# Adaptive layer-norm gated feed-forward block with split F16 matrix products

A Trainium2 kernel in Tile, and a series of changes to it. Each change is traced through the code, then its result is given.

The kernel handles 2048 tokens in eight units of `TU` = 256 token columns for each of two batch entries, and runs each unit through a Silu-gated feed-forward layer after adaptive normalization. The operands of the gate, up and down products are each scaled by a power of two and split into a high and a low F16 part, and three part products accumulate in PSUM under the tags "X", "Y" and "Z". Unit 0 also prepares the weights in its `later_tick` calls and stores them to DRAM tiles such as `dwd`, while later units build combined gate and up weights into `dq` and stream them through `Feed`. The buffers `rot`, `hbt`, `mix` and `H` are each used for several purposes in turn, so a later use is correct only where it is written after the last read of the earlier one. The generators `side` and `nxt` prepare the following unit between the matmuls, and the framework derives the semaphores from the order in which overlapping accesses are written.

## The inputs

The reference program's inputs, by name, type and shape:

~~~text
L0_attn_x: float32 [2, 2048, 1024]
L0_ffn_W_gate: float32 [2752, 1024]
L0_ffn_W_up: float32 [2752, 1024]
L0_ffn_W_down: float32 [1024, 2752]
L0_c: float32 [2, 1024]
L0_wmod: float32 [1024, 6144]
~~~

## The kernel

This version passes the check below. Parts that the changes do not touch are left out, as marked.

~~~python
from contextlib import ExitStack, contextmanager
import concourse.bass as bass
import concourse.tile as tile
from concourse import bass_isa, mybir
from concourse._compat import with_exitstack
F32 = mybir.dt.float32
F16 = mybir.dt.float16
I32 = mybir.dt.int32
AF = mybir.ActivationFunctionType
ALU = mybir.AluOpType
AX = mybir.AxisListType
PSUM = bass.MemoryType.PSUM
DRAM = bass.MemoryType.DRAM
P = 128
D = 1024
KB = D // P
NTOK = 2048
NCH = NTOK // P
FF = 2752
NF = FF // P
FT = FF - NF * P
NP = NF // 2
KD = 20
KH = KD // 2
TU = 256
NU = NTOK // TU
EPS = 1e-5
KSC = 4096.0
BF16 = mybir.dt.bfloat16
DN_STEPS = (("X", 1), ("Z", 5), ("Y", 6), ("X", 2), ("Y", 7), ("Z", 3), ("Y", 4))
LAST = ((0, 0, 0), (0, 0, 1), (0, 1, 0), (1, 0, 0), (1, 1, 0))
G_STEPS = (
# ... lines 33 to 59 left out
G_LEFT = (
# ... lines 61 to 74 left out
G_RIGHT = (
# ... lines 76 to 85 left out
G_OPERAND = (0, 1, 2, 3, 4, 5, 6, 7, 8, 9, 10, 11, 12, 13, 14, 15, 16, 17, 18, 19, 6, 5, 20, 21, 22, 23)
G_PLAIN = (9, 24, 16, 19, 23, 25, 26, 4)
G_ROWS = ((0, 0), (1, 1), (1, 0), (0, 1))
G_PIECES = (3, 7, 12, 17, 18, 22, 25)
PARTS = ((0, 0), (0, 1), (1, 0))
@with_exitstack
def adaln_kernel(ctx, tc, x, xT, wgp, wg20, wgl, wd, wd20, wd21, wmod, cT, out, nunits=NU):
    nc = tc.nc
    V, S, G, T, Q = nc.vector, nc.scalar, nc.gpsimd, nc.tensor, nc.sync
    const = ctx.enter_context(tc.tile_pool(name="const", bufs=1))
    small = ctx.enter_context(tc.tile_pool(name="small", bufs=2))
    tmp = ctx.enter_context(tc.tile_pool(name="tmp", bufs=2))
    evp = ctx.enter_context(tc.tile_pool(name="evp", bufs=2))
    wp = ctx.enter_context(tc.tile_pool(name="wp", bufs=5))
    dr = ctx.enter_context(tc.tile_pool(name="dr", bufs=1, space=DRAM))
    ps = ctx.enter_context(tc.tile_pool(name="ps", bufs=2, space=PSUM))
    def ct(shape, name, dt=F32):
        return const.tile(shape, dt, tag=name, name=name)
    big = ct([P, 3, KB * 2 * TU], "big")
    hbt = ct([P, 8 * 4 * TU], "hbt")
    H = ct([P, NF + 1, 2, TU], "H")
    rot = ct([P, 2 * KH * TU], "rot")
    mix = ct([P, 4 * D + 3 * 2 * TU], "mix")
    wt = mix[:, 0:2 * D].bitcast(F16).rearrange("p (a b c d) -> p a b c d", a=2, b=2, c=KB)
    hp = mix[:, 2 * D:3 * D].bitcast(F16).rearrange("p (a b c) -> p a b c", a=2, b=2)
    bct = ct([P, 2, 2, TU], "bct")
    rot16 = rot.bitcast(F16).rearrange("p (s h k c) -> p s h k c", s=2, h=2, k=KH)
    zt = big[:, 2].rearrange("p (k n c) -> p k n c", k=KB, n=2)
    made = [x[1] for x in G_RIGHT if x[0] == "e"]
    hb16 = hbt.bitcast(F16).rearrange("p (o h k c) -> p o h k c", o=16, h=2, k=2)
    rb16 = rot.bitcast(F16).rearrange("p (o h k c) -> p o h k c", o=10, h=2, k=2)
    hk16 = H[:, KD].rearrange("p n c -> p (n c)").bitcast(F16).rearrange("p (h k c) -> p h k c", h=2, k=2)
    homes = [hb16[:, i] for i in range(16)] + [rb16[:, i] for i in (5, 6, 7, 8, 9, 0, 1, 2, 3, 4)] + [hk16]
    def right_of(o):
        return homes[made.index(o)]
    def plain_of(k, n):
        return right_of(G_PLAIN[2 * k + n])
    def place(i):
        return mix[:, 3 * D + i * 2 * TU:3 * D + (i + 1) * 2 * TU]
    flat = lambda t: t.rearrange("p a b -> p (a b)")
    def xtile(u):
        return big[:, u % 2].rearrange("p (k n c) -> p k n c", k=KB, n=2)
    ident = ct([P, P], "ident")
    index = tmp.tile([P, P], F32, tag="acc", name="index", bufs=1)
# ... lines 130 to 134 left out
    at_p = ps.tile([P, 1], F32, tag="st", name="at_p")
# ... lines 136 to 146 left out
    def laid_out(col):
        pa = ps.tile([P, P], F32, tag="st", name="pa")
        T.matmul(pa, col.broadcast_to([P, P]), ident, start=True, stop=True)
        return pa
    def largest(pa):
        a = small.tile([P, 1], F32, tag="p2a", name="p2a")
        V.tensor_reduce(a, pa, AX.X, ALU.max)
        return a
    def bound(col):
        b = small.tile([P, 1], F32, tag="p2b", name="p2b")
        V.tensor_scalar(b, col, 1e-30, 1e38, ALU.max, ALU.min)
        return b
    def pow2_end(pa, s, inv):
        pow2_of(largest(pa), s, inv)
    def top(col):
        a = small.tile([P, 1], F32, tag="p2g", name="p2g", bufs=3)
        G.partition_all_reduce(a, col, P, bass_isa.ReduceOp.max)
        return a
    def pow2_of(a, s, inv):
        c = small.tile([P, 1], I32, tag="p2c", name="p2c")
# ... lines 167 to 169 left out
    def pow2_from_sumsq(col, s, inv):
        pow2_end(laid_out(bound(col)), s, inv)
    def sumsq(src, col):
        n = src.shape[-1] * (src.shape[-2] if src.ndim > 2 else 1)
        j = evp.tile([P, D], BF16, tag="junk", name="junk", bufs=1) if n <= D else mix[:, 4 * D:].bitcast(BF16)
# ... lines 175 to 179 left out
    def rsqrt(dst, v, shape, pool, tag):
        s = pool.tile(shape, F32, tag=tag, name=tag + "s")
# ... lines 182 to 193 left out
    def split(dst_hi, dst_lo, src, s, on_pool=False):
        high(dst_hi, src, s, on_pool)
        return V.scalar_tensor_tensor(dst_lo, src, s, dst_hi, ALU.mult, ALU.subtract)
    csT = ct([P, KB, 32], "csT")
    V.memset(csT, 0.0)
    craw = small.tile([P, KB, 2], F32, tag="craw", name="craw", bufs=1)
# ... lines 200 to 224 left out
    def mod_row(j, pm, E=S):
        row = evp.tile([P, 512], F32, tag="ev", name=f"row{j}", bufs=3)
        S.copy(row, pm) if E is S else E.tensor_copy(row, pm)
        return row
    def mod_turn(j, row, tag):
        pt = ps.tile([P, KB // 2, 2, 2], F32, tag=tag, name=f"pt{j}")
# ... lines 231 to 243 left out
    def mod_end(j, pm, tag):
        mod_put(j, mod_turn(j, mod_row(j, pm), tag))
    def mod_section(j, slots, tag):
        pm = ps.tile([P, 512], F32, tag=tag, name=f"pm{j}")
# ... lines 248 to 251 left out
    def gate(g):
        sg = small.tile([P, KB, 2], F32, tag="sg", name="sg")
        V.tensor_scalar(sg, g, 0.0, -0.5, ALU.is_ge, ALU.add)
        ab = small.tile([P, KB, 2], F32, tag="ab", name="ab")
# ... lines 256 to 260 left out
    stat = dr.tile([NU, 2, 2, TU], F32, tag="stat", name="stat")
    mods = {}
    NC = TU // P
    ENGINES = ("PE", "DVE", "Activation", "Pool")
    toks = ct([P, NU, 2, 2, NC], "toks")
    sums_ps = ps.tile([P, 512], F32, tag="Y", name="sums")
    z_first = [H[:, o:o + 4].rearrange("p (c a) n k -> p c (a n k)", c=2) for o in (12, 16)]
    def z_tiles(s):
        return x_tiles(s) if s else z_first
    def x_tiles(s):
        return [xnat[(2 * s + n) % len(xnat)] for n in range(2)]
    def x_load(s):
        for n in range(2):
            Q.dma_start(x_tiles(s)[n], x[n, s * TU:(s + 1) * TU, :].rearrange("(c p) e -> p c e", p=P))
    pzs = []
    TURNED = 5
# ... lines 277 to 279 left out
    def stats(s, n):
        if n == 0:
            st4s[s] = ps.tile([P, 3 * 2 * NC], F32, tag="X", name="st4")
        mv = st4s[s][:, 0:4 * NC].rearrange("p (n c t) -> p n c t", n=2, c=NC)
        for c in range(NC):
            st = small.tile([P, 2, 6], F32, tag="bst", name="bst")
# ... lines 286 to 288 left out
    def parts(s):
        mv = st4s[s][:, 0:4 * NC].rearrange("p (i t) -> p i t", t=2)
        return mv[:, :, 0], mv[:, :, 1], st4s[s][:, 4 * NC:]
    def root(s):
        mean, var, r = parts(s)
        S.activation(r, var, AF.Sqrt, bias=epst)
# ... lines 295 to 310 left out
    def stat_rows():
        n = NU * 4 * NC
        p16 = ps.tile([P, P], F32, tag="st", name="p16")
# ... lines 314 to 317 left out
    def x_turn(src, k):
        pz = ps.tile([P, 2, NC, P], F32, tag="Z", name="pz")
# ... lines 320 to 322 left out
        return pz
    def x_turned(dst, k, pz, E):
        d = dst[:, k].rearrange("p n (c t) -> p n c t", c=NC)
        S.copy(d, pz) if E is S else V.tensor_copy(d, pz)
    def add(s, i, g, src):
        for h in range(2):
            mark["sums", s] = T.matmul(sums_ps[32 * (g + h):32 * (g + h) + 32], pick[:, 2 - i:34 - i],
                                       src[:, h * 512:(h + 1) * 512], start=s == 0 and i == 0 and src is first_z[g // 2],
                                       stop=s == NU - 1, skip_group_check=True)
    first_z = [z_first[n][:, 0] for n in range(2)]
    def square(s, n, c):
        zq = wp.tile([P, 2 * KH * P], F16, tag="w", name="zq").bitcast(F32)[:, 0:D]
# ... lines 335 to 395 left out
    dgu = {(p, i): dr.tile([P, 2 * min(2, NF - 2 * p) * 4 * P], F16, tag=f"dgu{p}_{i}", name=f"dgu{p}_{i}")
           for p in range(NP + 1) for i in range(4)}
    NQ = NP // 2
    NL = 2 * 2 * 2 * P
    dq = {(q, j): dr.tile([P, 2 * NL], F16, tag=f"dq{q}_{j}", name=f"dq{q}_{j}") for q in range(NQ) for j in range(13)}
    s_q = ct([P, 2, NQ], "s_q")
    inv_q = ct([P, NQ], "inv_q")
    dgl = dr.tile([P, 2 * KB * P], F16, tag="dgl", name="dgl")
    dwd = {(m, i): dr.tile([P, 2 * KH * P], F16, tag=f"dwd{m}_{i}", name=f"dwd{m}_{i}")
           for m in range(4) for i in range(1, 8)}
    def wtile(n, name):
        return wp.tile([P, 2 * KH * P], F16, tag="w", name=name)[:, 0:n]
    def gu_src(p):
        return wgp[p] if p < NP else wg20
    PLAIN = {1: 0, 2: 1, 4: 3}
    def scale_of(sq, s, inv):
        c = small.tile([P, 1], F32, tag="sqc", name="sqc")
        V.tensor_reduce(c, sq, AX.X, ALU.max)
        pow2_from_sumsq(c, s, inv)
    def combine(q, i):
        a11, a12, a21, a22 = q
        if i == 6:
            V.tensor_tensor(a21, a11, a21, ALU.subtract)
            V.tensor_tensor(a22, a22, a21, ALU.subtract)
        if i == 5:
            V.tensor_tensor(a11, a22, a11, ALU.add)
        if i == 3:
            V.tensor_tensor(a12, a12, a22, ALU.subtract)
        return {3: a12, 5: a11, 6: a22, 7: a21}[i]
    class Pair:
        def __init__(self, p, slots, base=None):
# ... lines 427 to 429 left out
            self.sq = small.tile([P, 4 if base is None else 2], F32, tag="sqp", name="sqp", bufs=3)
            self.w = {}
        def load(self, blocks=(0, 2, 3, 1)):
            for i in blocks:
                mark["load"] = Q.dma_start(self.q[i], gu_src(self.p)[:, i])
        def sums(self, i):
            sumsq(self.q[i], self.sq[:, i:i + 1])
        def sums_of_two(self, i):
            sumsq(self.base[:, 2 * i * self.n:2 * (i + 1) * self.n], self.sq[:, i:i + 1])
        def scale_start(self):
            c = small.tile([P, 1], F32, tag="sqc", name="sqc")
            V.tensor_reduce(c, self.sq, AX.X, ALU.max)
            return bound(c)
        def scale_end(self, pa):
            pow2_end(pa, self.s, inv_gu[:, self.p:self.p + 1])
        def scale(self):
            self.scale_end(laid_out(self.scale_start()))
        def scale_of_top(self, a):
            pow2_of(a, self.s, inv_gu[:, self.p:self.p + 1])
        def inv(self):
            V.tensor_scalar(inv_f[:, self.p:self.p + 1], inv_gu[:, self.p:self.p + 1], mods["inv_h"], None, ALU.mult)
        def block(self, i):
            w = self.w[i] = wtile(2 * self.n, "wq")
            split(w[:, 0:self.n], w[:, self.n:], self.q[i], self.s, on_pool=i % 2 == 1 and self.p == 1)
            self.store(i, w)
        def high(self, i, on_pool):
# ... lines 456 to 460 left out
        def store(self, i, w):
            Q.dma_start(dgu[self.p, i], w)
    class Feed:
        def __init__(self, u):
            pairs_of = lambda p: [(dgu[p, i], 2 * min(2, NF - 2 * p) * 4 * P) for i in range(4)]
            self.items = [(dq[q, j], 2 * NL) for q in GROUPS[u] for j in range(13)]
            self.items += [x for p in as_is(u) for x in pairs_of(p)] + [(dgl, 2 * D)]
            self.w = []
            self.ahead()
        def ahead(self):
            while self.items and len(self.w) < AHEAD:
                src, n = self.items.pop(0)
                w = wtile(n, "wg")
                Q.dma_start(w, src)
                self.w.append(w)
        def take(self):
            w = self.w.pop(0)
            self.ahead()
            return w
    MADE = {1: (0, 1, 2), 2: (3,), 3: (4,)}
    GROUPS = {u: tuple(q for v in range(1, u) for q in MADE.get(v, ())) for u in range(NU)}
    def as_is(u):
        return [2 * q + i for q in range(NQ) if q not in GROUPS[u] for i in range(2)] + [NP]
    AHEAD = 4
    READY = 3
    def scales_of_groups():
        V.tensor_tensor(s_q[:, 0], s_gu[:, 0:NP:2], s_gu[:, 1:NP:2], ALU.min)
        V.tensor_single_scalar(s_q[:, 1], s_q[:, 0], -1.0, ALU.mult)
        V.tensor_tensor(inv_q, inv_f[:, 0:NP:2], inv_f[:, 1:NP:2], ALU.max)
    def build(groups):
        regions = [spare[:, i * D:(i + 1) * D] for i in range(4)] + [rot[:, i * D:(i + 1) * D] for i in range(4)]
        halves = lambda t: [t[:, i * 2 * TU:(i + 1) * 2 * TU].rearrange("p (f c) -> p f c", f=2) for i in range(2)]
        regs = [t.rearrange("p (f h c) -> p f h c", f=2, h=2)[:, :, h] for t in regions for h in range(2)]
        more = halves(rot[:, 4 * D:5 * D]) + halves(hpf)
        regs.append(more.pop(0))
        use = lambda x: [r for r in (x[1:3] + x[4:5] if x[0] == "o" else x[2:3]) if r != "t"]
        ends = {}
        for at, x in enumerate(G_LEFT):
            for r in use(x):
                if r < 16:
                    ends[r // 2] = at
        def load(q, i):
            pair, up = G_ROWS[i // 2]
            Q.dma_start(regions[i], gu_src(2 * q + pair)[:, 2 * up + i % 2])
        at_of = {r: i for i, (r, *_) in enumerate(G_STEPS)}
        starts = {}
        for at, x in enumerate(G_LEFT):
            for r in use(x):
                starts.setdefault(r // 2, at)
        for i in sorted(range(8), key=lambda i: starts[i]):
            load(groups[0], i)
        nt = ns = 0
        for q, nxt in zip(groups, groups[1:] + (None,)):
            last = None
            for at, x in enumerate(G_LEFT):
                reg = lambda r: last if r == "t" else regs[r]
                if x[0] == "o":
                    _, to, a, sign, b = x
                    if to == "t":
                        nt += 1
                        dst = more[nt % 3]
                    else:
                        dst = regs[to]
                    V.tensor_tensor(dst, reg(a), reg(b), ALU.add if sign == "+" else ALU.subtract)
                    if to == "t":
                        last = dst
                else:
                    _, r, src, sign = x
                    ns += 1
                    w = place(ns % 5).bitcast(F16).rearrange("p (h f c) -> p h f c", h=2, f=2)
                    s = s_q[:, int(sign < 0), q:q + 1]
                    split(w[:, 0], w[:, 1], reg(src), s)
                    j = at_of[r]
                    Q.dma_start(dq[q, j // 2][:, j % 2 * NL:(j % 2 + 1) * NL], w.rearrange("p h f c -> p (h f c)"))
                for i, e in ends.items():
                    if e == at and nxt is not None:
                        load(nxt, i)
                if x[0] == "e":
                    yield
    spare = hbt[:, KB * 2 * TU:]
    def four(base, n=D):
        return [base[:, i * n:(i + 1) * n] for i in range(4)]
    Hf = H.rearrange("p a n c -> p (a n c)")
    HT = 2 * TU
    PLACE = {2: spare, 3: mix[:, 0:4 * D], 4: Hf[:, 12 * HT:20 * HT], 5: mix[:, 0:4 * D], 6: Hf[:, 12 * HT:20 * HT],
             7: mix[:, 0:4 * D], 8: Hf[:, 14 * HT:22 * HT], 9: mix[:, 0:4 * D], 10: Hf[:, 18 * HT:22 * HT]}
    class Down:
        def __init__(self):
            n = self.n = KH * P
            self.q = [rot[:, i * n:(i + 1) * n] for i in range(4)]
            self.place = [spare[:, i * n:(i + 1) * n].bitcast(F16).rearrange("p (g h c) -> p g h c", g=2, h=2)
                          for i in range(3)]
            self.at, self.w = 0, {}
        def load(self, m, blocks):
            for i in blocks:
                Q.dma_start(self.q[i], wd[m][:, i])
        def sums(self, i):
            if i == 0:
                self.sq = small.tile([P, 2], F32, tag="sqd", name="sqd")
            sumsq(rot[:, 2 * i * self.n:2 * (i + 1) * self.n], self.sq[:, i:i + 1])
        def scale_start(self):
            c = small.tile([P, 1], F32, tag="sqc", name="sqc")
            V.tensor_reduce(c, self.sq, AX.X, ALU.max)
            return bound(c)
        def scale_of_top(self, m, a):
            pow2_of(a, s_wd, inv_wd[:, m:m + 1])
        def src(self, i):
            return self.q[{3: 1, 5: 0, 6: 3, 7: 2, **PLAIN}[i]].rearrange("p (g c) -> p g c", g=2)
        def highs(self, ids):
            for i in ids:
                self.w[i] = self.place[self.at % 3]
                self.at += 1
                high(self.w[i][:, :, 0], self.src(i), s_wd, False)
        def lows(self, m, ids):
            for i in ids:
                w = self.w.pop(i)
                V.scalar_tensor_tensor(w[:, :, 1], self.src(i), s_wd, w[:, :, 0], ALU.mult, ALU.subtract)
                Q.dma_start(dwd[m, i], w.rearrange("p g h c -> p (g h c)"))
    def prep_wd_last():
# ... lines 580 to 584 left out
        sq = small.tile([P, 2], F32, tag="sqt", name="sqt")
        for i, rr in enumerate((r, r1)):
            sumsq(rr, sq[:, i:i + 1])
        s = small.tile([P, 1], F32, tag="s_wl", name="s_wl", bufs=1)
# ... lines 589 to 596 left out
    class LeftOver:
        r = hpf
        def load(self):
            Q.dma_start(self.r, wgl)
        def sums(self):
            self.sq = small.tile([P, 1], F32, tag="sq1", name="sq1")
            sumsq(self.r, self.sq)
        def scale_start(self):
            return bound(self.sq)
        def high(self, a):
            s = self.s = small.tile([P, 1], F32, tag="swl", name="swl")
# ... lines 608 to 614 left out
    def mod_b_shift():
        mx = small.tile([P, 1], F32, tag="mx1", name="mx1", bufs=1)
# ... lines 617 to 619 left out
    def mod_b_start(mx1):
        mx = small.tile([P, 1], F32, tag="mx", name="mx")
# ... lines 622 to 624 left out
    def mod_b_end(pa):
        ma = largest(pa)
        pe = small.tile([P, 1], F32, tag="mpe", name="mpe")
        V.tensor_scalar(pe.bitcast(I32), ma.bitcast(I32), 0x7F800000, None, ALU.bitwise_and)
        r = small.tile([P, 1], F32, tag="p2r", name="p2r")
# ... lines 630 to 637 left out
    def prep(u):
        xt, z = xtile(u), zt
        def load(q):
            Q.dma_start(xt[:, q:q + 2].rearrange("p k n c -> p (k n c)"), xT[u][:, q * 2 * TU:(q + 2) * 2 * TU])
        load(0)
        Q.dma_start(bct, stat[u].partition_broadcast(P))
        E = V
# ... lines 645 to 654 left out
        new_acc = lambda: tmp.tile([P, 2 * TU], F32, tag="acc", name="acc", bufs=1)
        def total(acc, name):
            t = tmp.tile([P, 2 * TU], F32, tag="o", name=name, bufs=3)
            G.partition_all_reduce(t, acc, P, bass_isa.ReduceOp.add)
            S.activation(t, t, AF.Copy, scale=1.0 / D)
            return t
        acc = new_acc()
        for q in range(KB):
            o = tmp.tile([P, 2, TU], F32, tag="o", name="o", bufs=3)
# ... lines 664 to 674 left out
        for q in range(KB):
# ... lines 676 to 678 left out
            else:
                sq = tmp.tile([P, 2 * TU], F32, tag="o", name="sq", bufs=3)
# ... lines 681 to 685 left out
        r2 = tmp.tile([P, 2 * TU], F32, tag="r2", name="r2")
# ... lines 687 to 696 left out
    class Second:
# ... lines 698 to 701 left out
        def stat(self):
            Q.dma_start(bct, stat[1].partition_broadcast(P))
        def load(self, q):
            Q.dma_start(self.x[:, q:q + 2].rearrange("p k n c -> p (k n c)"), xT[1][:, q * 2 * TU:(q + 2) * 2 * TU])
        def z(self, ks):
# ... lines 707 to 710 left out
        def y_start(self, qs):
            for q in qs:
                o = self.o[q] = tmp.tile([P, 2, TU], F32, tag="o", name="o", bufs=3)
                for n in range(2):
                    S.activation(o[:, n], zt[:, q, 0], AF.Identity, scale=alpha[:, n, 0, q:q + 1], bias=beta[:, n, q:q + 1])
        def y_end(self, qs):
            for q in qs:
# ... lines 718 to 721 left out
                if q == 0:
                    self.acc = tmp.tile([P, 2 * TU], F32, tag="acc", name="acc", bufs=1)
                else:
                    V.tensor_tensor(self.acc, self.xf[:, 0] if q == 1 else self.acc, self.xf[:, q], ALU.add)
        def total(self, name):
            t = self.t = tmp.tile([P, 2 * TU], F32, tag="r2", name=name)
            G.partition_all_reduce(t, self.acc, P, bass_isa.ReduceOp.add)
        def mean(self):
            S.activation(self.t, self.t, AF.Copy, scale=1.0 / D)
# ... lines 731 to 733 left out
        def squares(self, qs):
            for q in qs:
                if q == 0:
                    sq = self.acc = tmp.tile([P, 2 * TU], F32, tag="acc", name="acc", bufs=1)
                else:
                    sq = self.o[q] = tmp.tile([P, 2 * TU], F32, tag="o", name="sq", bufs=3)
                S.activation(sq, self.zf[:, q], AF.Square)
        def add(self, qs):
            for q in qs:
                V.tensor_tensor(self.acc, self.acc, self.o.pop(q), ALU.add)
        def root(self):
            self.s = tmp.tile([P, 2 * TU], F32, tag="o", name="rs", bufs=3)
            S.activation(self.s, self.t, AF.Sqrt, bias=epst)
# ... lines 747 to 754 left out
            if i == 6:
                V.scalar_tensor_tensor(r, s, 1.5, r, ALU.add, ALU.mult)
        def rest(self):
            self.total("var")
            yield
            self.mean()
            self.root()
            self.r = tmp.tile([P, 2 * TU], F32, tag="r2", name="r2")
            yield
            for i in range(7):
                self.rsqrt(i)
                if i in (1, 3, 6):
                    yield
            for n in range(2):
                for q in range(KB):
                    V.scalar_tensor_tensor(zt[:, q, n], zt[:, q, n], mods["b1"][:, q, n:n + 1],
                                           self.r[:, n * TU:(n + 1) * TU], ALU.mult, ALU.mult)
                    S.activation(zt[:, q, n], zt[:, q, n], AF.Identity, bias=mods["sb"][:, q, n:n + 1])
                    if q % 2:
                        yield
    def first_y(between):
        x0 = xtile(0)
        nb = 2 * TU // P
        pm = ps.tile([P, P], F32, tag="st", name="pmean")
        out_tile = lambda: tmp.tile([P, 2, TU], F32, tag="o", name="o", bufs=3)
# ... lines 780 to 783 left out
        for q in range(KB):
# ... lines 785 to 787 left out
            else:
                po = ps.tile([P, 2, TU], F32, tag="XY"[q % 2], name="po")
# ... lines 790 to 799 left out
        mean = evp.tile([P, 512], F32, tag="ev", name="mean", bufs=3)[:, 0:P]
        V.tensor_copy(mean, pm)
        return spread(mean, "pm")
    def spread(rs, name):
        nb = 2 * TU // P
        pr = ps.tile([P, 2 * TU], F32, tag="st", name=name)
# ... lines 806 to 809 left out
    def first_dev(pm, between):
        nb = 2 * TU // P
        pv = ps.tile([P, P], F32, tag="st", name="pvar")
        for q in range(KB):
            V.tensor_tensor(zf0[:, q], xf0[:, q], pm, ALU.subtract)
            sq = (evp.tile([P, 2, TU], F32, tag="ev", name="sqe", bufs=3).rearrange("p n c -> p (n c)") if q % 2 else
                  tmp.tile([P, 2 * TU], F32, tag="o", name="sq", bufs=3))
# ... lines 817 to 839 left out
    def right_gu(u):
        regs = [zt[:, 2 * k:2 * k + 2, n] for k in range(4) for n in range(2)]
        if u > 1:
            regs.append(tmp.tile([P, 2 * TU], F32, tag="acc", name="reg", bufs=1).rearrange("p (k c) -> p k c", k=2))
        last = None
        for x in G_RIGHT:
# ... lines 846 to 848 left out
            if x[0] == "o":
                _, to, a, sign, b = x
                dst = (tmp.tile([P, 2 * TU], F32, tag="o", name="sum", bufs=3).rearrange("p (k c) -> p k c", k=2)
# ... lines 852 to 862 left out
    def gu_plain(p, tick, asq):
        nf = min(2, NF - 2 * p)
        inv = inv_f[:, p:p + 1]
        pt = {(m, f): ps.tile([P, 2, TU], F32, tag="XYZ"[(4 * p + 2 * m + f) % 3], name=f"g{m}{f}")
              for m in range(2) for f in range(nf)}
        for at, i in enumerate((0, 2, 1, 3) if p == 0 else range(4)):
# ... lines 869 to 877 left out
            if kh and m == 0:
                for f in range(nf):
                    pt["s", f] = evp.tile([P, 2, TU], F32, tag="ev", name="silp", bufs=3)
# ... lines 881 to 886 left out
    def gu_as_is(p, take, asq, tick):
        nf = min(2, NF - 2 * p)
        inv = inv_f[:, p:p + 1]
        pt = {(m, f): ps.tile([P, 2, TU], F32, tag="XYZ"[(4 * p + 2 * m + f) % 3], name=f"g{m}{f}")
              for m in range(2) for f in range(nf)}
        for i in range(4):
            m, kh = i // 2, i % 2
            w = take().rearrange("p (h f k c) -> p h f k c", h=2, f=nf, k=4)
            for f in range(nf):
                for k in range(4):
                    for j, (wa, ha) in enumerate(PARTS):
                        for n in range(2):
                            T.matmul(pt[m, f][:, n], w[:, wa, f, k], plain_of(2 * kh + k // 2, n)[:, ha, k % 2],
                                     start=kh == 0 and k == 0 and j == 0 and n == 0,
                                     stop=kh == 1 and k == 3 and j == 2, skip_group_check=True)
            if kh:
                for f in range(nf):
                    if m == 0:
                        sil = evp.tile([P, 2, TU], F32, tag="ev", name="silp", bufs=3)
                        mark["act"] = S.activation(sil, pt[m, f], AF.Silu, scale=inv)
                        pt["s", f] = sil
                    else:
                        mark["vec"] = V.scalar_tensor_tensor(H[:, 2 * p + f], pt[m, f], inv, pt["s", f], ALU.mult, ALU.mult)
            tick()
        sumsq(H[:, 2 * p:2 * p + nf].rearrange("p f n c -> p (f n c)"), asq[:, p:p + 1])
    def run_gen(g):
        return next(g, 0) != 0
    gbw = ct([P, KB, 2], "gbw")
    gbt = ct([P, KB, 2], "gbt")
    def gu_group(q, take, asq, tick):
        inv = inv_q[:, q:q + 1]
        acc = [ps.tile([P, 2, TU], F32, tag="XYZ"[i % 3], name=f"p{i}") for i in range(6)]
        e = [place(i).rearrange("p (f c) -> p f c", f=2) for i in range(5)]
        e.append(evp.tile([P, 2, TU], F32, tag="ev", name="e", bufs=3))
        for at, (r, a, first, reads) in enumerate(G_STEPS):
            if at % 2 == 0:
                w2 = take().rearrange("p (t h f k c) -> p t h f k c", t=2, h=2, f=2, k=2)
            w, right = w2[:, at % 2], right_of(G_OPERAND[r])
            for f in range(2):
                for k in range(2):
                    for j, (wa, ha) in enumerate(PARTS):
                        T.matmul(acc[a][:, f], w[:, wa, f, k], right[:, ha, k], start=first and f == 0 and k == 0 and j == 0,
                                 stop=k == 1 and j == 2, skip_group_check=True)
            for x in reads:
                if x[0] == "c":
                    mark["act"] = S.copy(e[x[1]], acc[a])
                elif x[0] == "s":
                    mark["act"] = S.activation(e[x[1]], e[x[1]], AF.Silu, scale=inv)
                elif x[0] == "h":
                    _, u, s, pair, n = x
                    p = 2 * q + pair
                    mark["vec"] = V.scalar_tensor_tensor(H[:, 2 * p:2 * p + 2, n], e[u], inv, e[s], ALU.mult, ALU.mult)
                else:
                    sign, src, dst = x
                    in0, in1 = (acc[a], e[src]) if sign == "r" else (e[src], acc[a])
                    mark["vec"] = V.tensor_tensor(e[dst], in0, in1, ALU.add if sign == "+" else ALU.subtract)
            tick(at)
        for p in (2 * q, 2 * q + 1):
            sumsq(H[:, 2 * p:2 * p + 2].rearrange("p f n c -> p (f n c)"), asq[:, p:p + 1])
    def gu_left_over(u, w, asq, between=lambda: None):
        pl = ps.tile([P, 2, TU], F32, tag="X", name="pl")
        w = w.rearrange("p (h k c) -> p h k c", h=2, k=KB)
        for n in range(2 if u else 1):
            for k in range(KB):
                for j, (wa, ha) in enumerate(PARTS):
                    T.matmul(pl[:, n] if u else pl.rearrange("p n c -> p (n c)"), w[:, wa, k],
                             plain_of(k // 2, n)[:, ha, k % 2] if u else hb0[:, ha, k], start=n == 0 and k == 0 and j == 0,
                             stop=k == KB - 1 and j == 2, skip_group_check=True)
        between()
        inv = inv_f[:, NP + 1:NP + 2]
        sl = place(0).rearrange("p (n c) -> p n c", n=2)
        up = evp.tile([P, 2, TU], F32, tag="ev", name="up", bufs=3)
        S.activation(sl[0:FT], pl[0:FT], AF.Silu, scale=inv[0:FT])
        S.activation(up[0:FT], pl[FT:P], AF.Copy, scale=inv[FT:P])
        V.memset(asq[:, NP + 1:NP + 2], 0.0)
        V.tensor_tensor(H[0:FT, NF], up[0:FT], sl[0:FT], ALU.mult)
        sumsq(H[0:FT, NF].rearrange("p n c -> p (n c)"), asq[0:FT, NP + 1:NP + 2])
    def unit(u, side, nxt):
        xt = xtile(u)
        asq = small.tile([P, NP + 2], F32, tag="asq", name="asq")
        sc = [small.tile([P, 1], F32, tag=f"sA{i}", name=f"sA{i}") for i in range(2)]
        iv = [small.tile([P, 1], F32, tag=f"iA{i}", name=f"iA{i}") for i in range(2)]
        def close_scale(i, lo, hi):
            c = small.tile([P, 1], F32, tag="cm", name="cm")
            V.tensor_reduce(c, asq[:, lo:hi], AX.X, ALU.max)
            pow2_from_sumsq(c, sc[i], iv[i])
        hq = {(i, n): H[:, KH * i:KH * (i + 1), n] for i in range(2) for n in range(2)}
        b11, b12, b21, b22 = hq[0, 0], hq[0, 1], hq[1, 0], hq[1, 1]
        CH = ((0, 4), (4, 7), (7, 10))
        def right_dn(si):
            i = DN_STEPS[si][1]
            dst = rot16[:, si % 2]
            for lo, hi in CH:
                c = lambda t: t[:, lo:hi]
                if i == 5:
                    V.tensor_tensor(c(b11), c(b12), c(b11), ALU.subtract)
                if i == 6:
                    V.tensor_tensor(c(b11), c(b22), c(b11), ALU.subtract)
                if i == 7:
                    V.tensor_tensor(c(b12), c(b22), c(b12), ALU.subtract)
                if i == 4:
                    V.tensor_tensor(c(b21), c(b21), c(b11), ALU.subtract)
                src = c({1: b11, 5: b11, 6: b11, 2: b21, 7: b12, 3: b22, 4: b21}[i])
                mark["lo", si] = split(dst[:, 0, lo:hi], dst[:, 1, lo:hi], src, sc[0])
                mark["hi", si] = mark["hi"]
        wd_last = prep_wd_last()
        taken = 0
        def tick(at=None, more=True):
            nonlocal taken
            taken += 1
            if "vec" not in mark:
                return
            with tc.issue_after(mark["vec"].ins), tc.issue_after(mark["act"].ins):
                if at_build is not None:
                    for _ in range(at_build[1]):
                        run_gen(at_build[0])
                if more and (at in G_PIECES or at is None and (u > 1 or taken % 4)):
                    run_gen(side)
        at_build = None
        if u == 0:
            for p in range(NP + 1):
                def tick(i):
                    if p == 0:
                        first_tick(i)
                    else:
                        later_tick(p, i, asq, sc[0], iv[0], lambda: right_dn(0))
                gu_plain(p, tick, asq)
        else:
            feed = feeds.pop(u)
            for q in GROUPS[u]:
                gu_group(q, feed.take, asq, tick)
            if u in MADE:
                at_build = build(MADE[u]), {1: 2, 2: 2, 3: 4}[u]
            for p in as_is(u)[:-1]:
                gu_as_is(p, feed.take, asq, tick)
            if at_build is not None:
                for _ in at_build[0]:
                    pass
                at_build = None
            close_scale(0, 0, NP)
            gu_as_is(NP, feed.take, asq, lambda: tick(more=u == 1))
        if u == 0:
            gu_left_over(u, left.w, asq, between=beside_left_over)
# ... lines 1030 to 1033 left out
            right_dn(0)
            gu_left_over(u, feed.take(), asq)
        close_scale(1, NP, NP + 2)
        @contextmanager
        def behind(si):
            with tc.issue_after(mark["lo", si].ins), tc.issue_after(mark["hi", si].ins):
                yield
        if u == 0:
            with behind(0):
                for m in range(KB):
                    V.tensor_scalar(gbw[:, m], mods[5][:, m], inv_wd[:, m % 4:m % 4 + 1], None, ALU.mult)
                next(wd_last)
        cA = small.tile([P, KB, 2], F32, tag="cA", name="cA")
        cB = small.tile([P, KB, 2], F32, tag="cB", name="cB")
        V.tensor_scalar(cA, gbw, iv[0], None, ALU.mult)
        if u:
            V.tensor_scalar(cB, gbt, iv[1], None, ALU.mult)
        acc = {(a, h): ps.tile([P, 2, TU], F32, tag=a, name=f"d{a}{h}") for a in "XYZ" for h in range(2)}
        def add_to(a, h, j, m, n):
            V.scalar_tensor_tensor(xt[:, m, n], acc[a, h][:, j], cA[:, m, n:n + 1], xt[:, m, n], ALU.mult, ALU.add)
        TO = {0: ("12", "21", "22"), 1: ("22",), 2: ("12",), 3: ("11",), 4: ("22",), 5: ("12",), 6: ("21",)}
        seen = set()
        for si, (a, i) in enumerate(DN_STEPS):
            if si + 1 < 7:
                right_dn(si + 1)
            else:
                for f in range(2):
# ... lines 1061 to 1063 left out
            for mm in range(4):
# ... lines 1065 to 1068 left out
                for k in range(KH):
                    for jj, (wa, ha) in enumerate(PARTS):
                        T.matmul(acc[a, h][:, j], w[:, k // 5, wa, k % 5], rot16[:, si % 2, ha, k], start=(a, h) not in seen,
                                 stop=k == KH - 1 and jj == 2, skip_group_check=True)
                        seen.add((a, h))
            for h in range(2):
                for to in TO[si]:
                    for j in range(2):
                        add_to(a, h, j, 2 * h + j + 4 * (to[0] == "2"), int(to[1] == "2"))
            if u == 0 and si < 2:
                with behind(si + 1):
                    next(wd_last)
                    if si == 0:
                        V.tensor_scalar(cB, gbt, iv[1], None, ALU.mult)
                    else:
                        scales_of_groups()
            if nxt is not None:
                if si < READY:
                    with behind(si + 1):
                        for _ in range(5):
                            run_gen(side)
                if si == READY:
                    for _ in side:
                        pass
                if si >= READY:
                    with behind(READY):
                        for _ in range((5, 6, 5, 5)[si - READY]):
                            run_gen(nxt)
        if nxt is not None:
            feeds[u + 1] = Feed(u + 1)
        for m in range(KB):
            pB = ps.tile([P, 2 * TU], F32, tag="XZ"[m % 2], name="pB")
            for i, (k, wa, ha) in enumerate(LAST):
                T.matmul(pB, wt[:, k, wa, m, :], hp[:, k, ha, :], start=i == 0, stop=i == len(LAST) - 1)
            for n in range(2):
                V.scalar_tensor_tensor(xt[:, m, n], pB[:, n * TU:(n + 1) * TU], cB[:, m, n:n + 1], xt[:, m, n],
                                       ALU.mult, ALU.add)
            if nxt is not None:
                run_gen(nxt)
            if nxt is None and m > 3:
                Q.dma_start(out[u][:, m:m + 1], xt[:, m:m + 1].rearrange("p m n c -> p m (n c)"))
            elif m % 2:
                Q.dma_start(out[u][:, m - 1:m + 1], xt[:, m - 1:m + 1].rearrange("p m n c -> p m (n c)"))
    def first_tick(i):
        if i == 0:
            for k, b in enumerate((0, 2, 1, 3)):
                pairs[0].store(b, first_w[b])
                second.load(2 * k)
        if i == 1:
            w5.append(mod_load(5, 3, slots[5:6]))
        if i == 2:
            pairs[1].scale_end(laid_out(bounds[1]))
            pairs[1].inv()
            for b in range(2):
                pairs[1].block(b)
            late.pop(0)()
        if i == 3:
            for b in range(2, 4):
# ... lines 1127 to 1130 left out
        if i > 1:
            steps_of(5, w5, (i - 2,))
    T_WD = {9 * m + 4: m for m in range(4)}
    LOADS = {}
    SUMS = {4 * q - 7 + b: ((q, b),) for q in range(3, NP) for b in range(2)} | {34: ((NP, 0), (NP, 1))}
    for q in (4, 5, 6, 7, 9):
        LOADS.update({4 * (q - 3) + b + 1: (q, (b,)) for b in range(4)})
    LOADS.update({21: (8, (3,)), 22: (8, (0,)), 23: (8, (1,)), 24: (8, (2,)),
                  31: (10, (0, 1)), 32: (10, (2, 3))})
    Z = {4: (0, 1), 5: (2, 3), 6: (4, 5), 7: (6, 7)}
    Y0 = {7: (0,), 8: (1,), 9: (2,), 14: (3,), 15: (4,), 16: (5,), 17: (6,), 18: (7,)}
    Y1 = {8: (0,), 9: (1,), 14: (2,), 15: (3,), 16: (4,), 17: (5,), 18: (6,), 23: (7,)}
    SUB = {26: (0, 1), 27: (2,), 32: (3, 4), 33: (5,), 34: (6,), 35: (7,)}
    SQ = {27: (0, 1), 28: (2,), 33: (3, 4), 34: (5,), 35: (6,), 36: (7,)}
    ADD = {28: (1,), 32: (2,), 34: (3, 4), 35: (5,), 36: (6,), 37: (7,)}
    def load_of(q, bs):
        if q not in pairs:
            pairs[q] = Pair(q, None, PLACE[q])
        pairs[q].load(bs)
    def later_tick(p, i, asq, s_h, inv_h, right):
        t = 4 * p + i
# ... lines 1152 to 1155 left out
        if t == 4:
            down.load(0, range(4))
        elif t in T_WD:
            down.load(T_WD[t], (0,))
        wd_at = [(t - t0, m) for t0, m in T_WD.items()]
        for d, m in wd_at:
            down.highs({6: (4, 1), 7: (2,), 8: (6, 5), 9: (7, 3)}.get(d, ()))
        if t == 4:
            tops[2] = top(pairs[2].scale_start())
        if i == 3 and p + 2 <= NP:
            tops[p + 2] = top(pairs[p + 2].scale_start())
        for g in (8, 9) if t == 5 else (t + 4,) if 5 < t < 4 * NP else ():
            pairs[g // 4].high(g % 4, False)
        for q, b in SUMS.get(t, ()):
            pairs[q].sums_of_two(b)
        if asqs and (i == 3 or t == 40):
            asqs.pop()()
        for d, m in wd_at:
            if d == 5:
                tops["wd"] = top(down.scale_start())
        if 4 < t <= 4 * NP:
            q, b = divmod(t + 3, 4)
# ... lines 1178 to 1180 left out
            if t == 35:
                left.load()
            pairs[q].store(b, pairs[q].w[b])
        if i == 0:
            close()
        for d, m in wd_at:
            down.lows(m, {6: (4, 1), 7: (2,), 8: (6, 5), 9: (7, 3)}.get(d, ()))
            for j in {7: (6, 5), 8: (3,)}.get(d, ()):
                combine(down.q, j)
            if d == 3:
                down.sums(0)
            if d == 4:
                down.sums(1)
        second.z(Z.get(t, ()))
        second.y_end(Y1.get(t, ()))
        second.y_start(Y0.get(t, ()))
        if t == 23:
            second.total("mean")
        if t == 25:
            second.mean()
        second.add(ADD.get(t, ()))
        second.sub(SUB.get(t, ()))
        second.squares(SQ.get(t, ()))
        if t == 38:
            left.sums()
        if t == 39:
            tops["left"] = top(left.scale_start())
        if t == 40:
            left.high(tops.pop("left"))
        if t == 41:
            left.low()
# ... lines 1212 to 1216 left out
        if t == 41:
            c = small.tile([P, 1], F32, tag="cm", name="cm")
            V.tensor_reduce(c, asq[:, 0:NP], AX.X, ALU.max)
            tops["h"] = top(bound(c))
        if t == 42:
            pow2_of(tops.pop("h"), s_h, inv_h)
        if t == 43:
            right()
        if i == 1:
            late.pop(0)()
        if t == 4:
            pairs[2].scale_of_top(tops.pop(2))
            pairs[2].inv()
        if i == 3 and p + 2 <= NP:
            pairs[p + 2].scale_of_top(tops.pop(p + 2))
            pairs[p + 2].inv()
        for d, m in wd_at:
            if d == 5:
                down.scale_of_top(m, tops.pop("wd"))
        if t in T_WD and t > 4:
            down.load(T_WD[t], (1, 2, 3))
        if t in (4, 5):
            steps_of(5, w5, (t - 2,))
        if t == 7:
            turn_of(5)
    def beside_left_over():
        for f in late:
            f()
    tops = {}
    w5 = []
    asqs = []
    down, left, second = Down(), LeftOver(), Second()
    feeds = {}
    bounds = {}
    pairs = {0: Pair(0, four(H[:, 12:20].rearrange("p a n c -> p (a n c)")))}
    in_order = ExitStack()
    in_order.enter_context(tc.manual_schedule(engines={mybir.EngineType.SP}))
# ... lines 1254 to 1264 left out
    def steps_of(j, ws, kks):
        if 0 in kks:
            pms[j] = ps.tile([P, 512], F32, tag="st" if j in (0, 1, 5) else "Z", name=f"pm{j}")
        for kk in kks:
            mod_mul(pms[j], kk, ws[kk])
    def row_of(j, E=S):
        rows[j] = mod_row(j, pms[j], E)
    def turn_of(j):
        pts[j] = mod_turn(j, rows[j], "st" if j in (0, 1, 5) else "Z")
# ... lines 1274 to 1319 left out
    pq = ps.tile([P, 4, 10], F32, tag="st", name="pq")
    row = evp.tile([P, 512], F32, tag="ev", name="srow", bufs=3)
    S.copy(row, sums_ps)
    dummy = small.tile([P, 1], F32, tag="dum", name="dum", bufs=1)
# ... lines 1324 to 1363 left out
    def in_y(q):
        if q in (1, 2, 4, 5):
            steps_of(3, w3, [(1, 2, 4, 5).index(q)])
# ... lines 1367 to 1383 left out
    rs = evp.tile([P, 512], F32, tag="ev", name="rs", bufs=3)[:, 0:P]
    rv = ps.tile([P, P], F32, tag="X", name="rv")
# ... lines 1386 to 1390 left out
    pw = ps.tile([P, 512], F32, tag="Y", name="pw")
    def warm(q):
        T.matmul(pw[0:32], ones[:, 0:32], xf0[:, q], start=True, stop=True, skip_group_check=True)
# ... lines 1394 to 1431 left out
def layouts(L0_attn_x, L0_ffn_W_gate, L0_ffn_W_up, L0_ffn_W_down, L0_c, L0_wmod):
    import numpy as np
    A = np.ascontiguousarray
# ... lines 1435 to 1457 left out
def kernel(**inputs):
# ... lines 1459 to 1463 left out
    for name, a in layouts(**{k: np.asarray(v) for k, v in inputs.items()}).items():
        arrays[f"in_{name}_dram"] = a
        args[name] = nc.dram_tensor(f"in_{name}_dram", a.shape, mybir.dt.from_np(a.dtype), kind="ExternalInput").ap()
    args["out"] = nc.dram_tensor("out_0_dram", (NU, P, KB, 2 * TU), F32, kind="ExternalOutput").ap()
# ... lines 1468 to 1474 left out
~~~

## The check

Each version is built for the chip and then run in the instruction-level simulator with its race detector on. The run must end, and the outputs must be finite and agree with the reference within bounds. A version can fail by a data race (a PSUM bank conflict among them), a semaphore race, a deadlock, NaN or inf, wrong values, a read of memory that it has not written, or a refusal by the build. The simulator fills memory that was never written with NaN and refuses most reads of bytes that still belong to an earlier tile. Tile gives a tile its slot at its first write; tiles of one tag take their slots in the order in which the code first writes them, while other ready work may be reordered; a deadlock over slots is found when the kernel is built.

## Change 1, to the kernel above

~~~diff
--- before.py
+++ after.py
@@ -755,6 +755,7 @@
             if i == 6:
                 V.scalar_tensor_tensor(r, s, 1.5, r, ALU.add, ALU.mult)
         def rest(self):
+            self.add((7,))
             self.total("var")
             yield
             self.mean()
@@ -1034,6 +1035,11 @@
             right_dn(0)
             gu_left_over(u, feed.take(), asq)
         close_scale(1, NP, NP + 2)
+        def down_tail(d, sums):
+            for j in sums:
+                combine(down.q, j)
+            down.highs(TAIL_WD[d])
+            down.lows(3, TAIL_WD[d])
         @contextmanager
         def behind(si):
             with tc.issue_after(mark["lo", si].ins), tc.issue_after(mark["hi", si].ins):
@@ -1077,6 +1083,8 @@
                         add_to(a, h, j, 2 * h + j + 4 * (to[0] == "2"), int(to[1] == "2"))
             if u == 0 and si < 2:
                 with behind(si + 1):
+                    if si == 0:
+                        down_tail(9, (3,))
                     next(wd_last)
                     if si == 0:
                         V.tensor_scalar(cB, gbt, iv[1], None, ALU.mult)
@@ -1131,6 +1139,7 @@
         if i > 1:
             steps_of(5, w5, (i - 2,))
     T_WD = {9 * m + 4: m for m in range(4)}
+    TAIL_WD = {8: (6, 5), 9: (7, 3)}
     LOADS = {}
     SUMS = {4 * q - 7 + b: ((q, b),) for q in range(3, NP) for b in range(2)} | {34: ((NP, 0), (NP, 1))}
     for q in (4, 5, 6, 7, 9):
@@ -1142,7 +1151,7 @@
     Y1 = {8: (0,), 9: (1,), 14: (2,), 15: (3,), 16: (4,), 17: (5,), 18: (6,), 23: (7,)}
     SUB = {26: (0, 1), 27: (2,), 32: (3, 4), 33: (5,), 34: (6,), 35: (7,)}
     SQ = {27: (0, 1), 28: (2,), 33: (3, 4), 34: (5,), 35: (6,), 36: (7,)}
-    ADD = {28: (1,), 32: (2,), 34: (3, 4), 35: (5,), 36: (6,), 37: (7,)}
+    ADD = {28: (1,), 32: (2,), 34: (3, 4), 35: (5,), 36: (6,)}
     def load_of(q, bs):
         if q not in pairs:
             pairs[q] = Pair(q, None, PLACE[q])
@@ -1159,7 +1168,7 @@
             down.load(T_WD[t], (0,))
         wd_at = [(t - t0, m) for t0, m in T_WD.items()]
         for d, m in wd_at:
-            down.highs({6: (4, 1), 7: (2,), 8: (6, 5), 9: (7, 3)}.get(d, ()))
+            down.highs({6: (4, 1), 7: (2,), **(TAIL_WD if m < 3 else {})}.get(d, ()))
         if t == 4:
             tops[2] = top(pairs[2].scale_start())
         if i == 3 and p + 2 <= NP:
@@ -1184,8 +1193,8 @@
         if i == 0:
             close()
         for d, m in wd_at:
-            down.lows(m, {6: (4, 1), 7: (2,), 8: (6, 5), 9: (7, 3)}.get(d, ()))
-            for j in {7: (6, 5), 8: (3,)}.get(d, ()):
+            down.lows(m, {6: (4, 1), 7: (2,), **(TAIL_WD if m < 3 else {})}.get(d, ()))
+            for j in {7: (6, 5), 8: (3,)}.get(d, ()) if m < 3 else ():
                 combine(down.q, j)
             if d == 3:
                 down.sums(0)
~~~

The change moves part of the last `wd` block's preparation from `later_tick` into `down_tail` in unit 0's down loop, and moves `second`'s last addition into `rest`. Two things are to be checked: whether every `dwd[3, i]` that the down steps load has been written, and whether `rot` still holds the blocks of `down.q` when `down_tail` reads them, given `right_dn`'s writes through `rot16`.

`T_WD = {9 * m + 4: m for m in range(4)}` starts block 3 at `t` = 31, so `d` = 6 and 7 fall at `t` = 37 and 38, where `lows` stores `dwd[3, 4]`, `dwd[3, 1]` and `dwd[3, 2]`. `**(TAIL_WD if m < 3 else {})` drops `d` = 8 and 9 for this block. The only call of the new function is `down_tail(9, (3,))`, which stores `dwd[3, 7]` and `dwd[3, 3]`. The pair `TAIL_WD[8]` = (6, 5) is never used for block 3, so `dwd[3, 5]` and `dwd[3, 6]` have no writer.

`down.q` is `rot` in four parts of 1280 F32 words, and each `rot16` slot covers two of them. At `si` = 0 both `right_dn(0)` and `right_dn(1)` precede `down_tail`, so `combine(down.q, 3)` and `highs` read F16 operands in place of weights. This second fault spoils products 7 and 3, which `DN_STEPS` takes at steps 4 and 5. Step 1, `("Z", 5)`, comes earlier: it loads `dwd[3, 5]`, DRAM that was never written, and every element of it is NaN.

Verdict: it produces NaN or inf.

Result: the version produced NaN or inf.

~~~text
NonfiniteError: dwd3_5_261 has 327680 nan elements, 100%
~~~

## Change 2, to the kernel above

~~~diff
--- before.py
+++ after.py
@@ -755,6 +755,7 @@
             if i == 6:
                 V.scalar_tensor_tensor(r, s, 1.5, r, ALU.add, ALU.mult)
         def rest(self):
+            self.add((7,))
             self.total("var")
             yield
             self.mean()
@@ -1040,6 +1041,8 @@
                 yield
         if u == 0:
             with behind(0):
+                down.highs((6, 7))
+                down.lows(3, (6, 7))
                 for m in range(KB):
                     V.tensor_scalar(gbw[:, m], mods[5][:, m], inv_wd[:, m % 4:m % 4 + 1], None, ALU.mult)
                 next(wd_last)
@@ -1131,6 +1134,7 @@
         if i > 1:
             steps_of(5, w5, (i - 2,))
     T_WD = {9 * m + 4: m for m in range(4)}
+    OF_WD = 3 * ({6: (4, 1), 7: (2,), 8: (6, 5), 9: (7, 3)},) + ({6: (4, 1), 7: (2,), 8: (5, 3)},)
     LOADS = {}
     SUMS = {4 * q - 7 + b: ((q, b),) for q in range(3, NP) for b in range(2)} | {34: ((NP, 0), (NP, 1))}
     for q in (4, 5, 6, 7, 9):
@@ -1142,7 +1146,7 @@
     Y1 = {8: (0,), 9: (1,), 14: (2,), 15: (3,), 16: (4,), 17: (5,), 18: (6,), 23: (7,)}
     SUB = {26: (0, 1), 27: (2,), 32: (3, 4), 33: (5,), 34: (6,), 35: (7,)}
     SQ = {27: (0, 1), 28: (2,), 33: (3, 4), 34: (5,), 35: (6,), 36: (7,)}
-    ADD = {28: (1,), 32: (2,), 34: (3, 4), 35: (5,), 36: (6,), 37: (7,)}
+    ADD = {28: (1,), 32: (2,), 34: (3, 4), 35: (5,), 36: (6,)}
     def load_of(q, bs):
         if q not in pairs:
             pairs[q] = Pair(q, None, PLACE[q])
@@ -1159,7 +1163,7 @@
             down.load(T_WD[t], (0,))
         wd_at = [(t - t0, m) for t0, m in T_WD.items()]
         for d, m in wd_at:
-            down.highs({6: (4, 1), 7: (2,), 8: (6, 5), 9: (7, 3)}.get(d, ()))
+            down.highs(OF_WD[m].get(d, ()))
         if t == 4:
             tops[2] = top(pairs[2].scale_start())
         if i == 3 and p + 2 <= NP:
@@ -1184,8 +1188,8 @@
         if i == 0:
             close()
         for d, m in wd_at:
-            down.lows(m, {6: (4, 1), 7: (2,), 8: (6, 5), 9: (7, 3)}.get(d, ()))
-            for j in {7: (6, 5), 8: (3,)}.get(d, ()):
+            down.lows(m, OF_WD[m].get(d, ()))
+            for j in {7: (6, 5), 8: (3,)}.get(d, ()) if m < 3 else (6, 5, 3) if d == 7 else ():
                 combine(down.q, j)
             if d == 3:
                 down.sums(0)
~~~

The change defers products 6 and 7 of the last `wd` block until after `right_dn(0)`, does that block's combinations in one tick, and moves `second`'s last addition into `rest`. Two things are to be checked: whether `down.q[2]` and `down.q[3]` stay intact in `rot` until those products are split, and whether the last square keeps its "o" slot until `rest` adds it without blocking other tiles.

`src` maps product 7 to `q[2]` and product 6 to `q[3]`, which are `rot` words 2560 to 5119. `right_dn(0)`, called at `t` = 43, writes `rot16[:, 0]`, which is words 0 to 2559, or `q[0]` and `q[1]`. Their last readers, products 5 and 3, are split at `t` = 39. The combinations run at `t` = 38, after the `lows` of products 4, 1 and 2, and `combine` with 3 changes only `q[1]`. The next write of words 2560 and up is `right_dn(1)`, written in the down loop after `down.lows(3, (6, 7))`, so it waits for those reads. All seven `dwd[3, i]` are stored before the loop, and products 6 and 7 are needed at steps 2 and 4.

At `t` = 36 `second.add` pops square 6 before `second.squares` writes square 7. That square then holds one of three "o" slots, and two stay free. `rest` adds it before `total("var")` reads `self.acc` and before `root` takes its "o" tile. `nxt` starts only after `side` has been emptied at `si == READY`. The sum therefore has all eight squares, and no tile waits behind the held slot.

Verdict: it passes the check.

Result: the version passed the check.

## Change 3, on top of change 2

~~~diff
--- before.py
+++ after.py
@@ -1035,17 +1035,21 @@
             right_dn(0)
             gu_left_over(u, feed.take(), asq)
         close_scale(1, NP, NP + 2)
+        def down_tail(d, sums):
+            for j in sums:
+                combine(down.q, j)
+            down.highs(TAIL_WD[d])
+            down.lows(3, TAIL_WD[d])
         @contextmanager
         def behind(si):
             with tc.issue_after(mark["lo", si].ins), tc.issue_after(mark["hi", si].ins):
                 yield
         if u == 0:
             with behind(0):
-                down.highs((6, 7))
-                down.lows(3, (6, 7))
                 for m in range(KB):
                     V.tensor_scalar(gbw[:, m], mods[5][:, m], inv_wd[:, m % 4:m % 4 + 1], None, ALU.mult)
                 next(wd_last)
+                down_tail(8, (6, 5))
         cA = small.tile([P, KB, 2], F32, tag="cA", name="cA")
         cB = small.tile([P, KB, 2], F32, tag="cB", name="cB")
         V.tensor_scalar(cA, gbw, iv[0], None, ALU.mult)
@@ -1134,7 +1138,7 @@
         if i > 1:
             steps_of(5, w5, (i - 2,))
     T_WD = {9 * m + 4: m for m in range(4)}
-    OF_WD = 3 * ({6: (4, 1), 7: (2,), 8: (6, 5), 9: (7, 3)},) + ({6: (4, 1), 7: (2,), 8: (5, 3)},)
+    TAIL_WD = {8: (6, 5), 9: (7, 3)}
     LOADS = {}
     SUMS = {4 * q - 7 + b: ((q, b),) for q in range(3, NP) for b in range(2)} | {34: ((NP, 0), (NP, 1))}
     for q in (4, 5, 6, 7, 9):
@@ -1163,7 +1167,7 @@
             down.load(T_WD[t], (0,))
         wd_at = [(t - t0, m) for t0, m in T_WD.items()]
         for d, m in wd_at:
-            down.highs(OF_WD[m].get(d, ()))
+            down.highs({6: (4, 1), 7: (2,), **(TAIL_WD if m < 3 else {})}.get(d, ()))
         if t == 4:
             tops[2] = top(pairs[2].scale_start())
         if i == 3 and p + 2 <= NP:
@@ -1188,8 +1192,8 @@
         if i == 0:
             close()
         for d, m in wd_at:
-            down.lows(m, OF_WD[m].get(d, ()))
-            for j in {7: (6, 5), 8: (3,)}.get(d, ()) if m < 3 else (6, 5, 3) if d == 7 else ():
+            down.lows(m, {6: (4, 1), 7: (2,), **(TAIL_WD if m < 3 else {})}.get(d, ()))
+            for j in {7: (6, 5), 8: (3,)}.get(d, ()) if m < 3 else ():
                 combine(down.q, j)
             if d == 3:
                 down.sums(0)
~~~

The change replaces the deferred products 6 and 7 of the last `wd` block by a `down_tail` call for 6 and 5 after `next(wd_last)`, and removes `OF_WD`. Two things are to be checked: whether `down.q` in `rot` still holds the operands that `combine` and `highs` read after `right_dn(0)`, and whether every `dwd[3, i]` that the down steps load has been written.

The version it starts from combined block 3 at `t` = 38. Here `if m < 3 else ()` keeps `combine` away from block 3 in `later_tick`, and `down_tail(8, (6, 5))` does it after `right_dn(0)`, which `right()` called at `t` = 43. `q[0]` is `rot` words 0 to 1279. `rot16[:, 0, 0]` is ten `k` of 256 F16 elements, the same 1280 words, and now holds the high parts for step 0.

`combine` with 6 reads `a11`, so it takes pairs of F16 elements as F32 weights. `combine` with 5 then runs `V.tensor_tensor(a11, a22, a11, ALU.add)` and writes F32 sums over those high parts. A later reader, besides the split of product 5, is step 0's matmul on `rot16[:, si % 2, ha, k]` with `ha` = 0, ordered after that write. It takes each F32 word as two F16 elements, and a low half with all five F16 exponent bits set and a nonzero fraction is NaN.

For the second place, `TAIL_WD[9]` is never used for block 3, so `dwd[3, 7]` and `dwd[3, 3]` have no writer. Steps 4 and 5 need them, and step 0 has met the NaN in `rot` before that.

Verdict: it produces NaN or inf.

Result: the version produced NaN or inf.

~~~text
NonfiniteError: rot_78 has 167 nan elements, 0.5096435546875%
~~~
